# A change to a kernel

A Trainium2 kernel in Tile. Each change is traced through the code before it is run; then its result is given, and at the end why.

## The kernel

This version passes the check below. Parts that the changes do not touch are left out, as marked.

~~~python
import math
from contextlib import ExitStack
import concourse.bass as bass
import concourse.tile as tile
from concourse import mybir
from concourse.bass import ds
from concourse.masks import make_identity
from concourse._compat import with_exitstack
F32 = mybir.dt.float32
BF16 = mybir.dt.bfloat16
I32 = mybir.dt.int32
AF = mybir.ActivationFunctionType
ALU = mybir.AluOpType
AX = mybir.AxisListType
PSUM = bass.MemoryType.PSUM
DRAM = bass.MemoryType.DRAM
P = 128
KS = 19
NO_NODE = 1 << 20
MASKED = -1.0e30
FLOOR = -1.0e29
EPS = 1e-5
SLOPE = 0.2
# ... lines 24 to 30 stand in the diff
GP = 4
BUDGET = 8.5
STEP = 135
LEAD = 4
WIDE = 191
BITS = 6
OWN = 1024
# ... lines 38 to 40 left out
def nodes_before(e: int, mean: float) -> tuple[int, int]:
# ... lines 42 to 63 left out
):
    nc = tc.nc
    N, D = x.shape
    E = src.shape[0]
    L, R = w_rel.shape[0], w_rel.shape[1]
    KH = D // P
    NT = -(-N // P)
    BP = -(-E // (P * KS))
    EP = BP * KS
    NB = P * BP
    HX = D + 1
# ... lines 75 to 77 left out
    consts = ctx.enter_context(tc.tile_pool(name="consts", bufs=1))
    dram = ctx.enter_context(tc.tile_pool(name="dram", bufs=1, space=DRAM))
    accp = ctx.enter_context(tc.tile_pool(name="accp", bufs=1))
# ... lines 81 to 94 left out
    with tc.tile_pool(name="prep", bufs=1) as prep, \
            tc.tile_pool(name="prep_ps", bufs=1, space=PSUM) as prep_ps:
# ... lines 97 to 113 left out
        nc.vector.scalar_tensor_tensor(et[:, :, 0, :], src_s, float(R), typ_s,
                                       op0=ALU.mult, op1=ALU.add)
# ... lines 116 to 125 left out
        nc.vector.tensor_reduce(lo_b, dst_s, AX.X, ALU.min)
        nc.vector.tensor_reduce(hi_b, dst_s, AX.X, ALU.max)
# ... lines 128 to 135 left out
        shape = [P, NT, BP]
        over_t = lambda a: a.unsqueeze(1).to_broadcast(shape)
        over_b = lambda a: a.unsqueeze(2).to_broadcast(shape)
        has = prep.tile(shape, F32)
        key = prep.tile(shape, F32)
# ... lines 141 to 145 left out
        nc.vector.tensor_reduce(keys[:, 0:NT], key, AX.X, ALU.max)
        nc.vector.tensor_tensor(key, has, over_t(down), ALU.mult)
        nc.vector.tensor_reduce(keys[:, NT:2 * NT], key, AX.X, ALU.max)
# ... lines 149 to 152 left out
        nc.vector.tensor_reduce(k_max[:2 * NT, :], k_ps[:2 * NT, :], AX.X, ALU.max)
        r_ps = prep_ps.tile([P, P], F32)
        nc.tensor.transpose(r_ps, k_max.to_broadcast([P, P]), ident)
        lo_r = prep.tile([1, NT], F32)
        nc.vector.tensor_scalar(lo_r, r_ps[0:1, NT:2 * NT], -1.0, float(NB),
                                op0=ALU.mult, op1=ALU.add)
# ... lines 159 to 161 left out
        nc.vector.tensor_reduce(span_i, span_r, AX.X, ALU.max)
    span = nc.values_load(span_i, min_val=0, max_val=NB)
    acc = accp.tile([P, NT, D], F32)
    def windows(body):
        nc.vector.tensor_copy(first, first0)
        with tc.For_i(0, span, P):
            with tc.tile_pool(name="ewp", bufs=4) as ewp:
                for t in range(NT):
                    at = nc.sync.value_load(first[0:1, t:t + 1], min_val=0, max_val=NB)
                    ew = ewp.tile([P, 3 * KS], I32, name="ew")
                    nc.sync.dma_start(ew, etab[ds(at, P), :])
                    local = ewp.tile([P, KS], F32, name="local")
                    nc.vector.tensor_scalar(local, ew[:, 2 * KS:], float(-t * P), None,
                                            op0=ALU.add)
                    body(t, ew, local)
            nc.vector.tensor_scalar(first, first, float(P), float(NB), op0=ALU.add, op1=ALU.min)
    def gather(to: bass.AP, table: bass.AP, index: bass.AP):
        nc.gpsimd.indirect_dma_start(
            out=to, out_offset=None, in_=table,
            in_offset=bass.IndirectOffsetOnAxis(ap=index, axis=0))
    by_edge = [P, KS, P]
    nodes_b = iota_n.unsqueeze(1).to_broadcast(by_edge)
    def load_x(pool, ts: list[int]):
        xt = pool.tile([P, 4, D], F32, name="xt")
        if rows(ts[-1]) < P:
            nc.vector.memset(xt, 0.0)
            for i, t in enumerate(ts):
# ... lines 189 to 194 left out
    def normalized(pool, xt: bass.AP, n: int):
# ... lines 196 to 204 left out
        for i in range(n):
            nc.vector.tensor_scalar(xn[:, i, :], xt[:, i, :], mv[:, i, 0:1], rstd[:, i:i + 1],
                                    op0=ALU.subtract, op1=ALU.mult)
        return xn
    def relu_t(pool, ps_pool, a: bass.AP):
        pt = ps_pool.tile([P, KH, P], F32, name="pt", bufs=2)
        for k in range(KH):
            nc.tensor.transpose(pt[:, k, :], a[:, k * P:(k + 1) * P], ident)
        ht = pool.tile([P, KH, P], F32, name="ht")
        nc.scalar.activation(ht, pt, AF.Relu)
        return ht
    with tc.tile_pool(name="weights", bufs=2) as wp:
# ... lines 217 to 226 left out
        def transform(pool, ps_pool, t: int, ht: bass.AP, weights):
            wr, wo, bb = weights
            xs = pool.tile([P, R * D], F32, name="xs", bufs=1)
            for g in range(R // 2):
# ... lines 231 to 234 left out
                to = xs[:, 2 * g * D:(2 * g + 2) * D]
                if g % 2:
                    nc.scalar.copy(to, ps.rearrange("p r e -> p (r e)"))
                else:
                    nc.vector.tensor_copy(to, ps.rearrange("p r e -> p (r e)"))
# ... lines 240 to 245 left out
        with tc.tile_pool(name="tw", bufs=2) as tw, \
                tc.tile_pool(name="tps", bufs=2, space=PSUM) as tps:
            for ts in groups:
                xt = load_x(tw, ts)
                xn = normalized(tw, xt, len(ts))
                for i, t in enumerate(ts):
                    transform(tw, tps, t, relu_t(tw, tps, xn[:, i, :]), weights)
        for l in range(L):
            if l + 1 < L:
                weights = load_weights(l + 1)
            with tc.tile_pool(name="sw", bufs=2) as sw, \
                    tc.tile_pool(name="sps", bufs=2, space=PSUM) as sps:
                def add_messages(t: int, ew, local):
# ... lines 259 to 261 left out
                    hot = sw.tile(by_edge, F32, name="hot")
                    nc.vector.tensor_tensor(
                        hot, local.unsqueeze(2).to_broadcast(by_edge), nodes_b, ALU.is_equal)
                    ps = sps.tile([P, D], F32, name="agg")
                    for j in range(KS):
                        nc.tensor.matmul(ps, hot[:, j, :], msg[:, j, :],
# ... lines 268 to 281 left out
    for to, of in ((bv_s, bv), (wq_s, wq), (wk_s, wk)):
# ... lines 283 to 285 left out
    for to, of in ((bq_s, bq), (bk_s, bk)):
# ... lines 287 to 294 left out
    with tc.tile_pool(name="hw", bufs=3) as hw, \
# ... lines 296 to 318 left out
    with tc.tile_pool(name="aw", bufs=2) as aw, \
# ... lines 320 to 399 left out
):
# ... lines 401 to 403 left out
    L, R = w_rel.shape[0], w_rel.shape[1]
    KH = D // P
    HX = D + 1
    NT = -(-N // P)
    NG = E // GE
    REST = E - NG * GE
    KR = -(-math.ceil(REST * (1 - N / E) + 4) // P) if REST else 0
    NC = NG * GK + KR
    PB = GP * GK
    NB = -(-NC // PB)
    NW = -(-(NC - LAST) // CW) + 1
# ... lines 415 to 419 left out
    NA = -(-CW // PART)
    mean = NC * P / N
    near = [(nodes_before(P * k, mean)[0], nodes_before(P * k + P, mean)[1]) for k in range(PART)]
    far = [nodes_before(P * PART * a, mean) for a in range(NA)]
# ... lines 424 to 427 left out
    spans = {n: P if n > PART else P // 2 for n in ranges}
    for n in ranges:
        ranges_w[n][-1] = (ranges_w[n][-1][0], spans[n])
    LANES = far[-1][1] + near[-1][1]
    WMAX = R * max(b - a for a, b in near)
    WMAX_W = max(b - a for n in ranges for a, b in ranges_w[n])
# ... lines 434 to 436 left out
    keep = ctx.enter_context(tc.tile_pool(name="keep", bufs=1))
    dram = ctx.enter_context(tc.tile_pool(name="tables", bufs=1, space=DRAM))
# ... lines 439 to 448 left out
    src_t = keep.tile([P, NC], I32)
    seg = keep.tile([P, NC], F32)
    seg_p = keep.tile([P, NW], F32)
    loc = keep.tile([P, NC], F32)
    loc_p = keep.tile([P, NW], F32)
    own = keep.tile([P, NC], BF16)
# ... lines 455 to 457 left out
    part_i = keep.tile([1, NA, NW], I32)
# ... lines 459 to 468 left out
    raw_k = [[n // 2, n - 1][:2 if t < MORE else 1] for t, n in enumerate(sizes)]
    raws = ctx.enter_context(tc.tile_pool(name="raws", bufs=1, side="right")).tile(
        [P, NW, 1, D], F32)
    def gather_raw(to: bass.AP, t: int, j: int):
        c = first_c[t] + raw_k[t][j]
        nc.gpsimd.indirect_dma_start(
            out=to, out_offset=None, in_=x,
# ... lines 476 to 485 left out
    first = ctx.enter_context(ExitStack())
    first.enter_context(tc.manual_schedule())
    nw = first.enter_context(tc.tile_pool(name="nw", bufs=4))
    xts = []
    def load_x(eng):
# ... lines 491 to 495 left out
        else:
            nc.vector.memset(xt[:, len(ts) - 1, :], 0.0)
            for i, t in enumerate(ts):
                eng.dma_start(xt[:rows(t), i, :], x[t * P:t * P + rows(t), :])
        xts.append(xt)
# ... lines 501 to 523 left out
    def roots(g: int):
        n = len(groups[g])
        a, b_ = ready[g]
        if a is None:
# ... lines 528 to 533 left out
    def scales(g: int):
# ... lines 535 to 537 left out
        if mv is None:
# ... lines 539 to 560 left out
    def store(g: int):
# ... lines 562 to 567 left out
        else:
            for i, t in enumerate(ts):
                nc.sync.dma_start(tab[0][t * P:t * P + rows(t), :],
                                  hml[:rows(t), i].rearrange("p s d -> p (s d)"))
    def pass_on(g: int, work, budget: float):
# ... lines 573 to 594 left out
    with tc.tile_pool(name="prep", bufs=1) as prep, \
            tc.tile_pool(name="prep_ps", bufs=1, space=PSUM) as prep_ps, \
            tc.tile_pool(name="moves", bufs=1, space=PSUM) as mps:
        WL = WIDE + 2
        LB = NG // GP
        def load_edges(name: str, a: bass.AP, front: int, fill: int, eng):
# ... lines 601 to 603 left out
            def load(to: bass.AP, g: int, i: int, dims):
                at = a.offset + g * GE + i * STEP - LEAD
                eng.dma_start(to, bass.AP(tensor=a.tensor, offset=at, ap=dims))
# ... lines 607 to 634 left out
        for _ in range(2):
# ... lines 636 to 638 left out
        for _ in range(5):
# ... lines 640 to 643 left out
        for h in range(1, GP):
            nc.vector.tensor_scalar(t0, lane[:PB], h * GK - 0.5, -float(GK), op0=ALU.is_ge,
# ... lines 646 to 650 left out
        nc.vector.tensor_scalar(t0, place, GK - 1.5, float(MOVES + 1), op0=ALU.is_ge, op1=ALU.mult)
# ... lines 652 to 655 left out
        nc.vector.tensor_scalar(off, place, float(STEP - P), float(-LEAD - OWN), op0=ALU.mult,
                                op1=ALU.add)
        low = prep.tile([PB, NB], I32)
        nc.vector.tensor_scalar(low, first_d, off, None, op0=ALU.add)
# ... lines 660 to 662 left out
        lows_n = {}
        wides = {}
        for n in ranges:
            lows[n] = prep.tile([P, n], F32, name=f"lows{n}")
            lows_n[n] = keep.tile([P, n], F32, name=f"lows_n{n}")
            wides[n] = prep.tile([P, n], F32, name=f"wides{n}")
            for k, (lo, hi) in enumerate(ranges[n]):
# ... lines 670 to 675 stand in the diff
        nc.gpsimd.memset(zero_f, 0.0)
        nc.sync.dma_start(tab[0][N:N + P, :], zero)
        nc.sync.dma_start(hx[N:N + P, :], zero_f)
        low_f = prep.tile([PB, NB], F32)
        nc.vector.tensor_scalar_mul(low_f, low, float(R))
        diag = prep.tile([PB, NB, PB], F32)
        nc.vector.tensor_tensor(
            diag[:PB], ident[:PB, :PB].unsqueeze(1).to_broadcast([PB, NB, PB]),
            low_f[:PB].unsqueeze(2).to_broadcast([PB, NB, PB]), ALU.mult)
        low_b = prep.tile([P, NC], F32, name="low_b")
        flat = diag.rearrange("p b c -> p (b c)")
        for c0 in range(0, NC, 4 * PB):
            c1 = min(c0 + 4 * PB, NC)
            pb = prep_ps.tile([P, 4 * PB], F32, name="turn", bufs=3)
            nc.tensor.matmul(pb[:, :c1 - c0], ones[:PB], flat[:PB, c0:c1], start=True, stop=True)
            nc.vector.tensor_copy(low_b[:, c0:c1], pb[:, :c1 - c0])
# ... lines 692 to 697 left out
        nc.vector.tensor_tensor(dif, dst_r[:, :, 1:], dst_r[:, :, :WIDE + 1], ALU.subtract)
        ends = prep.tile([PB, NB, WIDE], I32)
        nc.gpsimd.tensor_tensor(ends, src_r[:, :, :WIDE], dst_r[:, :, :WIDE], ALU.subtract)
        nc.gpsimd.tensor_tensor(ends, ends, ends, ALU.add)
        nc.gpsimd.tensor_tensor(ends, ends, dif[:, :, 1:], ALU.add)
        nc.gpsimd.tensor_tensor(ends, ends, dif[:, :, :WIDE], ALU.mult)
        def compact(bs: slice):
            nb = bs.stop - bs.start
            step = 0.2 * nb
            nc.vector.tensor_tensor(ahead[:, bs], dst_r[:, bs, :WIDE],
                                    low[:, bs].unsqueeze(2).to_broadcast([PB, nb, WIDE]),
                                    ALU.subtract)
            yield step
            w = word[:, bs]
            nc.vector.scalar_tensor_tensor(w, ahead[:, bs], 8.0, typ_r[:, bs, :WIDE], op0=ALU.mult,
                                           op1=ALU.add)
            yield step
            nc.vector.scalar_tensor_tensor(nxt[:, bs], typ_r[:, bs, 1:WIDE + 1], 1.0,
                                           dif[:, bs, 1:], op0=ALU.add, op1=ALU.mult)
            yield step
            nc.vector.scalar_tensor_tensor(w, nxt[:, bs], 512.0, w, op0=ALU.mult, op1=ALU.add)
# ... lines 719 to 727 left out
            for part, m in ((slice(0, LEAD), not_first),
                            (slice(GE - (GK - 1) * STEP + LEAD, WIDE), not_last)):
                nc.vector.tensor_tensor(w[:, :, part], w[:, :, part], m.unsqueeze(2).to_broadcast(
                    [PB, nb, part.stop - part.start]), ALU.bitwise_and)
            if bs.stop > LB:
                past = some[:, LB, :]
                nc.vector.tensor_scalar(past, dst_r[:, LB, :WIDE], float(N), float(MOVES + 1),
                                        op0=ALU.is_ge, op1=ALU.mult)
                nc.vector.tensor_scalar_add(past, past, -1.0)
                nc.vector.tensor_tensor(word[:, LB, :], word[:, LB, :], past, ALU.bitwise_and)
# ... lines 738 to 740 left out
            for k in range(BITS):
                m = mps.tile([PB, 4, WIDE], I32, name="m")
                s_, n1 = 1 << k, n - (1 << k)
                nc.vector.tensor_scalar(m[:, :nb, :n1], w[:, :, s_:n], 28 - k, 31,
                                        op0=ALU.logical_shift_left, op1=ALU.arith_shift_right)
                nc.vector.copy_predicated(w[:, :, :n1], m[:, :nb, :n1], w[:, :, s_:n])
# ... lines 747 to 749 left out
        def unpack(bs: slice, name: str):
            shift, mask = {"src": (14, (1 << 13) - 1), "at": (0, (OWN + 63) * 8), "rel": (0, 7),
# ... lines 752 to 758 left out
        def turned(name: str, only: int | None = None):
            for b in range(0, NB, 4) if only is None else [only]:
                pt = prep_ps.tile([P, 4 * PB], F32, name="turn", bufs=3)
                c0, c1 = b * PB, min((b + 4) * PB, NC)
                for i in range(b, min(b + 4, NB)):
                    n = min(PB, NC - i * PB)
                    nc.tensor.transpose(pt[:, (i - b) * PB:(i - b) * PB + n],
                                        parts_f[name][:n, i, :], ident[:n, :n])
                yield pt[:, :c1 - c0], slice(c0, c1)
        def tables():
            dst_t = prep.tile([P, NC], F32)
            seg_t = prep.tile([P, NC], F32)
            for pt, cs in turned("at"):
                nc.vector.tensor_tensor(dst_t[:, cs], pt, low_b[:, cs], ALU.add)
            for pt, cs in turned("rel"):
                nc.vector.tensor_tensor(seg_t[:, cs], pt, dst_t[:, cs], ALU.add)
            yield 2.0
            for pt, cs in turned("own"):
                nc.scalar.copy(own[:, cs], pt)
            front = prep.tile([1, NW], F32)
            nc.vector.memset(front[:, 0:1], -1.0)
            for at, view, k in by_window(dst_t):
                nc.vector.tensor_scalar_mul(base[:, at], view[0:1, :, 0], 1.0 / R)
            for at, view in in_front(dst_t):
# ... lines 783 to 797 stand in the diff
            base_b = prep.tile([P, NW], F32)
            nc.vector.tensor_copy(base_b, b_ps[:, 0, :])
            seg_b = prep.tile([P, NA, NW], F32)
            nc.vector.tensor_scalar_mul(seg_b, b_ps, float(R))
            yield 1.5
            over = prep.tile([PB, NB, P], F32, name="part", bufs=2).rearrange("p b c -> p (b c)")[:, :NC]
            for (at, l_v, n), (_, d_v, _), (_, sg_v, _), (_, st_v, _), (_, o_v, _) in zip(
                    by_window(loc), by_window(dst_t), by_window(seg), by_window(seg_t),
                    by_window(over)):
                shape = [P, at.stop - at.start, n]
# ... lines 808 to 819 stand in the diff
                                        ALU.subtract)
                yield 1.5
            nc.vector.memset(loc_p[:, 0:1], -1.0)
            nc.vector.memset(seg_p[:, 0:1], -1.0)
            for at, view in in_front(dst_t):
                nc.vector.scalar_tensor_tensor(loc_p[:, at], view, 1.0 / R, base_b[:, at],
                                               op0=ALU.mult, op1=ALU.subtract)
            for at, view in in_front(seg_t):
                nc.vector.tensor_tensor(seg_p[:, at], view, seg_b[:, 0, at], ALU.subtract)
# ... lines 829 to 836 left out
            def at_most(a: bass.AP, most: float):
                v = next(vs)
                v = viol[:a.shape[0], v:v + 1]
                nc.vector.tensor_reduce(v, a, AX.X if len(a.shape) == 2 else AX.XY, ALU.max)
                nc.vector.tensor_scalar_add(v, v, -(most + 0.5))
            def at_least(a: bass.AP, least: float):
                v = next(vs)
                v = viol[:a.shape[0], v:v + 1]
                nc.vector.tensor_reduce(v, a, AX.X if len(a.shape) == 2 else AX.XY, ALU.min)
                nc.vector.tensor_scalar(v, v, -1.0, least - 0.5, op0=ALU.mult, op1=ALU.add)
# ... lines 847 to 849 left out
            at_most(over, -1.0)
            scr = prep.tile([P, NC], F32, name="low_b")
            nc.vector.scalar_tensor_tensor(scr, seg, float(-4 * OWN), seg, op0=ALU.is_gt, op1=ALU.mult)
            at_least(scr, 0.0)
# ... lines 854 to 860 left out
            for rows_, bs in ((PB, slice(0, LB)), (NG % GP * GK + KR, slice(LB, LB + 1))):
                at_least(ahead[:rows_, bs, 0], float(OWN))
                at_most(ahead[:rows_, bs, WIDE - 1], float(OWN + (1 << BITS) - 1))
            end = GE - 1 - (GK - 1) * STEP + LEAD
            for rows_, bs in ((PB, slice(0, LB)), (NG % GP * GK, slice(LB, LB + 1))):
                if rows_:
                    t_ = prep.tile([PB, NB], F32, name="t_", bufs=2)
                    nc.vector.tensor_scalar(t_[:rows_, bs], ahead[:rows_, bs, end], -1.0,
                                            float(OWN + end - (P - 1)), op0=ALU.mult, op1=ALU.add)
                    nc.vector.tensor_scalar(t_[:rows_, bs], t_[:rows_, bs], is_last[:rows_], None,
                                            op0=ALU.mult)
                    at_most(t_[:rows_, bs], 0.0)
# ... lines 873 to 881 stand in the diff
            row = prep.tile([1, NW], F32)
            nc.vector.tensor_sub(row[:, :NW - 1], base[:, 1:], base[:, :NW - 1])
            at_most(row[:, :NW - 1], float(P))
            at_most(base[:, 0:1], 0.0)
            at_most(base[:, NW - 2:NW - 1], float(N - P))
            at_most(base[:, NW - 1:NW], float(N - 1))
            at_least(base[:, NW - 1:NW], float(N - spans[LAST]))
            yield 2.5
            bad = prep.tile([P, 1], F32)
            nc.vector.tensor_reduce(bad, viol, AX.X, ALU.max)
            yield 0.2
            bad_ps = prep_ps.tile([P, P], F32)
            nc.tensor.transpose(bad_ps, bad.to_broadcast([P, P]), ident)
            yield 0.1
            bad_m = prep.tile([1, 1], F32)
            nc.vector.tensor_reduce(bad_m, bad_ps[0:1, :], AX.X, ALU.max)
# ... lines 898 to 905 left out
            nc.vector.tensor_scalar_min(lane_w, lane_w, float(N - 1))
            nc.vector.tensor_copy(last_c, lane_w)
            yield 0.4
        def index():
            for b in range(0, NB, 4):
# ... lines 911 to 914 left out
                for pt, cs in turned("src", b):
                    nc.vector.tensor_scalar_min(src_t[:, cs], pt, float(N - 1))
# ... lines 917 to 920 left out
            for name in ("at", "rel", "own"):
# ... lines 922 to 927 left out
        for _ in work:
            pass
    more = ctx.enter_context(tc.tile_pool(name="more", bufs=1, side="right")).tile(
# ... lines 931 to 938 left out
    def ordered_path():
        cst = path.enter_context(tc.tile_pool(name="cst", bufs=1))
        cps = path.enter_context(tc.tile_pool(name="cps", bufs=1, space=PSUM))
# ... lines 942 to 947 left out
        bs = path.enter_context(tc.tile_pool(name="bs", bufs=3))
        def gather(to: bass.AP, table: bass.AP, index: bass.AP, upto: int = N):
            nc.gpsimd.indirect_dma_start(
                out=to, out_offset=None, in_=table[:upto, :],
                in_offset=bass.IndirectOffsetOnAxis(ap=index, axis=0))
        def at_base(t: int, after: bass.AP):
            first = bs.tile([1, 1], I32, name="first")
            nc.vector.scalar_tensor_tensor(first, after[0:1, 0:1], 0.0, base[:, t:t + 1],
                                           op0=ALU.mult, op1=ALU.add)
            return nc.sync.value_load(first[0:1, 0:1], min_val=0,
                                      max_val=N - P if t < NW - 1 else N - 1)
        with ExitStack() as s:
            s.enter_context(tc.manual_schedule())
            wp = s.enter_context(tc.tile_pool(name="weights", bufs=1))
            mp = s.enter_context(tc.tile_pool(name="msgs", bufs=22))
            op = s.enter_context(tc.tile_pool(name="hots", bufs=2))
# ... lines 964 to 970 stand in the diff
            STEPS = UPTO + 3
            RAW = 6
            heads = []
            W_ROWS = KH * R + KH + 1
            spare = [raws[:, i, 0, :] for i in range((L - 1) * W_ROWS, NW)]
            for name in ("q", "k"):
                heads.append([spare.pop(), one.tile([P, 1], F32, name=f"b{name}"),
                              spare.pop(), one.tile([P, 1], F32, name=f"c{name}")])
            zeros = one.tile([P, KH, R, LANES - P], F32)
            nc.vector.memset(zeros, 0.0)
            ones_p = one.tile([P, P], F32)
            nc.vector.memset(ones_p, 1.0)
            ident_b = one.tile([P, P], BF16)
            nc.vector.tensor_copy(ident_b, ident)
            LATE = N - P
            EARLY = sizes[0] - 1
            parts_e = [range(a, min(a + PART, EARLY)) for a in range(0, EARLY, PART)]
            src_f = one.tile([P, EARLY], F32)
            nc.vector.tensor_scalar_add(src_f, src_t[:, :EARLY], float(-LATE))
            known = one.tile([P, EARLY], F32)
            nc.vector.tensor_single_scalar(known, src_f, -0.5, op=ALU.is_le)
            src_e = one.tile([P, EARLY], I32)
            nc.vector.tensor_tensor(src_e, src_t[:, :EARLY], known, ALU.mult)
            seg_e = one.tile([P, EARLY], F32)
# ... lines 995 to 1001 stand in the diff
                oh = mp.tile([P, 3, D], BF16, name="msg").rearrange("p s d -> p (s d)")
                oh = oh[:, :n * P].rearrange("p (k m) -> p k m", k=n)
                nc.vector.tensor_tensor(
                    oh, up[:, :P].unsqueeze(1).to_broadcast([P, n, P]),
                    src_f[:, k0:k1].unsqueeze(2).to_broadcast([P, n, P]), ALU.is_equal)
                hot = {}
                for j in range(0, n, 3):
                    js = range(j, min(j + 3, n))
                    width = R * max(hi - lo for lo, hi in ranges[sizes[0]][k0 + j:k0 + js.stop])
                    to = mp.tile([P, 3, D], BF16, name="msg")[:, :len(js), :width]
                    nc.vector.tensor_tensor(
                        to, up[:, :width].unsqueeze(1).to_broadcast([P, len(js), width]),
                        seg[:, k0 + j:k0 + js.stop].unsqueeze(2).to_broadcast([P, len(js), width]),
                        ALU.is_equal)
                    hot.update((i, to[:, i - j, :]) for i in js)
                bank = ops.tile([P, P * R // 2], F32, name="pl")
                for j, k in enumerate(ks):
                    lo, hi = ranges[sizes[0]][k]
                    nc.tensor.matmul(bank[:, R * lo:R * hi], oh[:, j, :], hot[j][:, :R * (hi - lo)],
                                     start=(j == 0), stop=(j == n - 1), skip_group_check=True)
                nc.scalar.copy(late[:, a, :R * hi], bank[:, :R * hi])
# ... lines 1023 to 1036 stand in the diff
            def load_weights(l: int):
                if l == 0:
                    wr = wp.tile([P, KH, R, D], F32, name="wr")
                    wo = wp.tile([P, KH, D], F32, name="wo")
                    bb = wp.tile([P, D], F32, name="bb")
                else:
                    i = (l - 1) * W_ROWS
                    wr = raws[:, i:i + KH * R, 0, :].rearrange("p (k r) d -> p k r d", k=KH)
# ... lines 1045 to 1052 left out
            def load_head():
                nc.sync.dma_start(wv_s, wv.rearrange("(k p) e -> p k e", p=P))
                nc.sync.dma_start(bv_s, rows_bcast(bv, D))
                for (w, b, _, _), w_of, b_of in zip(heads, (wq, wk), (bq, bk)):
                    nc.sync.dma_start(w, rows_bcast(w_of, D))
                    nc.sync.dma_start(b, rows_bcast(b_of, 1))
            def turn_heads():
                for w, b, u, c in heads:
# ... lines 1061 to 1063 left out
                    pt = ops.tile([P, P * R // 2], F32, name="pt")[:, :KH * P].rearrange(
                        "p (k f) -> p k f", k=KH)
                    for h in range(KH):
# ... lines 1067 to 1071 left out
                        nc.tensor.matmul(pt[:, h, :], ones_p, diag[:, h, :], start=(h == 0),
                                         stop=(h == KH - 1), skip_group_check=True)
                    nc.scalar.copy(u, pt.rearrange("p h f -> p (h f)"))
# ... lines 1075 to 1077 left out
            def norm_split(msg: bass.AP, xr: bass.AP):
# ... lines 1079 to 1083 left out
                nc.vector.tensor_scalar(v, v, mv[:, 0, 0:1], rstd[:, 0:1], op0=ALU.subtract,
# ... lines 1085 to 1087 left out
                nc.vector.scalar_tensor_tensor(v, v, 0.0, msg[:, 0, :], op0=ALU.max,
                                               op1=ALU.subtract)
# ... lines 1090 to 1093 left out
            def count_loops(t: int):
                n = sizes[t]
                c0 = first_c[t]
                width = max(hi - lo for lo, hi in ranges_w[n])
                rel = op.tile([P, CW], F32, name="rel")
                nc.vector.tensor_sub(rel[:, :n], loc[:, c0:c0 + n], lows_n[n])
                hot = op.tile([P, CW, WMAX_W], BF16, name="hot_n")
                nc.vector.tensor_tensor(
                    hot[:, :n, :width], up[:, :width].unsqueeze(1).to_broadcast([P, n, width]),
                    rel[:, :n].unsqueeze(2).to_broadcast([P, n, width]), ALU.is_equal)
                yield
                pl = ops.tile([P, P * R // 2], F32, name="pl")[:, :P]
                for k, (lo, hi) in enumerate(ranges_w[n]):
                    nc.tensor.matmul(pl[:, lo:hi], own[:, c0 + k:c0 + k + 1].to_broadcast([P, P]),
                                     hot[:, k, :hi - lo], start=(k == 0), stop=(k == n - 1),
                                     skip_group_check=True)
                    if k % 2:
                        yield
                nc.scalar.copy(loops[:, t, :spans[n]], pl[:, :spans[n]])
                yield
            def own_rows(t: int, xt: bass.AP, ag: bass.AP):
                m = spans[sizes[t]]
                x_t = rp.tile([P, KH, P], F32, name="x_t", bufs=2)
                pt = ops.tile([P, P * R // 2], F32, name="pt")[:, :KH * P].rearrange(
                        "p (k f) -> p k f", k=KH)
                for k in range(KH):
                    for i in range(3):
                        nc.tensor.matmul(pt[:, k, :m], xt[:m, i, k * P:(k + 1) * P],
                                         ident_b[:m, :m], start=(k == 0 and i == 0),
                                         stop=(k == KH - 1 and i == 2), skip_group_check=True)
                nc.scalar.copy(x_t[:, :, :m], pt[:, :, :m])
                if m == P:
                    nc.scalar.copy(ag[:, :, :, P:], zeros)
                yield x_t
                for r in range(R):
                    nc.vector.scalar_tensor_tensor(
                        ag[:, :, r, :m], loops[:, t, :m].unsqueeze(1).to_broadcast([P, KH, m]),
                        float(r + 1), x_t[:, :, :m], op0=ALU.is_equal, op1=ALU.mult)
                    if r % 3 == 2:
                        yield x_t
            def evacuate(bank, ag: bass.AP, at, m: int):
                to = ag[:, :, :, :m] if at is None else ag[:, :, :, ds(at, m)]
                nc.vector.tensor_tensor(
                    to, to, bank[:, :, :R * m].rearrange("p h (n r) -> p h r n", r=R), ALU.add)
            def finish(l: int, at, x_t: bass.AP, x0, ag: bass.AP, t: int):
                wr, wo, bb = weights[l]
                m = spans[sizes[t]]
                last = l + 1 == L
# ... lines 1142 to 1148 stand in the diff
                po = ops.tile([P, D], F32, name="po")
                done = 0
                for i in range(parts):
                    upto = len(todo) * (i + 1) // parts
                    for r, h in todo[done:upto]:
                        if r < R:
                            nc.tensor.matmul(po[:m], ag[:, h, r, :m], wr[:, h, r, :],
                                             start=(r == 0 and h == 0), stop=False,
                                             skip_group_check=True)
                        else:
                            nc.tensor.matmul(po[:m], x_t[:, h, :m], wo[:, h, :], start=False,
                                             stop=(h == KH - 1), skip_group_check=True)
# ... lines 1161 to 1164 left out
                if not last:
# ... lines 1166 to 1168 left out
                    nc.vector.scalar_tensor_tensor(v[:m], v[:m], 0.0, hml[:m, 0, :], op0=ALU.max,
                                                   op1=ALU.subtract)
# ... lines 1171 to 1173 left out
                    nc.sync.dma_start(tab[l + 1][ds(at, m), :],
# ... lines 1175 to 1177 left out
                nc.vector.scalar_tensor_tensor(x1[:m, 0, :], v[:m], 0.0, x0[:m], op0=ALU.max,
                                               op1=ALU.add)
                mv, rstd = moments(rp, x1, 1, m)
                nc.sync.dma_start(xa[ds(at, m), :], x1[:m, 0, :])
# ... lines 1182 to 1192 left out
                for c, (_, _, u, off) in enumerate(heads):
                    nc.vector.scalar_tensor_tensor(scr[:m], row[:m, :D], 1.0, u[:m], op0=ALU.mult,
                                                   op1=ALU.mult, accum_out=qk[:m, c:c + 1])
                    to = k_n[:m, t:t + 1] if c else row[:m, D:HX]
                    nc.vector.tensor_add(to, qk[:m, c:c + 1], off[:m])
                    if c == 0:
                        nc.sync.dma_start(hx[ds(at, m), :], row[:m])
            order = [(t, k) for t in range(NW) for k in range(sizes[t])]
            for _ in count_loops(0):
# ... lines 1202 to 1208 left out
            def make_hots():
                l, i = divmod(len(hots), NC)
# ... lines 1211 to 1222 left out
                width = R * max(hi - lo for lo, hi in ranges[sizes[t]][k:k + n])
                pair = op.tile([P, 2, WMAX], BF16, name="hots", bufs=5)
                nc.vector.tensor_tensor(
                    pair[:, :n, :width], up[:, :width].unsqueeze(1).to_broadcast([P, n, width]),
                    of[:, i:i + n].unsqueeze(2).to_broadcast([P, n, width]), ALU.is_equal)
                for j in range(n):
                    hots.append((pair[:, j, :], hot_p if j == 0 else None))
# ... lines 1230 to 1232 left out
            to_copy = []
            own_of = {}
            bank = part_at = ag = x0 = x_t = rows_of = counts = xl = ag_e = None
            def load_own(l: int, t: int):
                at = nc.sync.value_load(base_i[0:1, t:t + 1], min_val=0 if t < NW - 1 else LATE,
                                        max_val=N - P if t < NW - 1 else N - 1)
                xt = rp.tile([P, 3, D], BF16, name="xt", bufs=2)
                nc.sync.dma_start(xt.rearrange("p s d -> p (s d)"), tab[l][ds(at, P), :])
                own_of[l, t] = (at, xt)
            def add(bank, msg, hot, lo: int, hi: int, begin: bool):
                for h in range(KH):
# ... lines 1244 to 1250 stand in the diff
            for l in range(L):
                ahead = None
                for i, (t, k) in enumerate(order):
                    n = sizes[t]
                    final = t == NW - 1
                    lo, hi = ranges[n][k]
                    early = l > 0 and t == 0 and k < EARLY
                    if k == 0:
                        at, xt = own_of.pop((l, t))
                        ag = ap_.tile([P, KH, R, LANES], F32, name="ag")
                        rows_of = own_rows(t, xt, ag)
                        counts = in_hand
                        if l == 0 and t + 2 < NW:
                            in_hand = count_loops(t + 2)
                        if l == L - 1 and final:
                            x0 = spare.pop()
                            gather(x0, x, last_c)
                        if l == 0 and t in (NW - 16, NW - 8):
                            load_weights(1 if t == NW - 16 else 2)
# ... lines 1270 to 1276 stand in the diff
                        msg = mp.tile([P, 3, D], BF16, name="msg")
                        to = msg.rearrange("p s d -> p (s d)")
                        if early:
                            gather(to, tab[l], src_e[:, i:i + 1], LATE)
                        else:
                            gather(to, tab[l], src_t[:, i:i + 1])
                    if len(hots) < min(l * NC + i + AHEAD, L * NC):
                        make_hots()
                    hot, hot_p = hots[l * NC + i]
                    if hot_p is not None:
                        add(bank, ahead, hot_p, 0, R, True)
                    add(bank, msg, hot, R * lo, R * hi, k % PART == 0 and hot_p is None)
                    ahead = msg
                    for c in to_copy:
                        evacuate(*c)
                    to_copy = []
                    if k % PART == 0:
# ... lines 1294 to 1307 stand in the diff
                                raw_m[r] = op.tile([P, 3, D], BF16, name="raw_m", bufs=2)
                                made.append(norm_split(raw_m[r], raw_rows(t, j)))
                        for f in list(made):
                            if next(f, "done") == "done":
                                made.remove(f)
                        if k == CW - 4:
                            next(in_hand, None)
                        if k:
                            next(counts, None)
                    for _ in range(0 if k == 0 else 2 if final else 1):
                        x_t = next(rows_of, x_t)
                    for _ in range(2 if final or early else 1):
                        for f in list(unfinished):
                            if next(f, "done") == "done":
                                unfinished.remove(f)
                    if k == CW // 2 and (not final or l + 1 < L):
                        load_own(l + final, 0 if final else t + 1)
                    if l == L - 1 and t == 1 and k == CW // 2:
                        turn_heads()
                    if k == n - 1:
                        unfinished.append(finish(l, at, x_t, x0, ag, t))
            for c in to_copy:
                evacuate(*c)
            for f in unfinished:
                for _ in f:
                    pass
        with ExitStack() as s:
            mp = s.enter_context(tc.tile_pool(name="heads", bufs=48))
            ep = s.enter_context(tc.tile_pool(name="edges", bufs=6))
            cp = s.enter_context(tc.tile_pool(name="logits", bufs=2))
            rp = s.enter_context(tc.tile_pool(name="rows2", bufs=2))
            aps = s.enter_context(tc.tile_pool(name="aps", bufs=1, space=PSUM))
            NE = CW + 2
            ahead = None
            for t in range(NW):
                n, m = sizes[t], spans[sizes[t]]
                refs = [] if ahead is None else [(ahead, loc_p[:, t:t + 1])]
                for k in range(n):
# ... lines 1346 to 1348 left out
                    refs.append((msg, loc[:, c:c + 1]))
                ahead = refs[-1][0]
                mine = rp.tile([P, HX], F32, name="mine")
                refs.append((mine, lane))
# ... lines 1353 to 1359 left out
                for g, js in enumerate(chunks):
                    pq = aps.tile([P, 4, P], F32, name="pq", bufs=3)
                    for i, j in enumerate(js):
# ... lines 1363 to 1365 left out
                        if j == 0:
                            at = at_base(t, other)
                            xt = rp.tile([P, D], F32, name="xt")
                            nc.sync.dma_start(xt[:m], xa[ds(at, m), :])
                            nc.vector.tensor_add(xt[:m], xt[:m], bv_s[:m])
                            nc.sync.dma_start(mine, hx[ds(at, P), :])
# ... lines 1372 to 1376 left out
                    to = c_t[:m, js[0] * P:(js[-1] + 1) * P]
                    nc.scalar.activation(to, flat, AF.Identity, scale=SLOPE, bias=k2)
                    nc.vector.tensor_reduce(tops[:m, g:g + 1], flat, AX.X, ALU.max)
                    nc.vector.scalar_tensor_tensor(to, flat, k1, to, op0=ALU.add, op1=ALU.max)
                ng = len(chunks)
                top, m2, neg, tot, inv = (sm[:m, i:i + 1] for i in range(1, 6))
                nc.vector.tensor_reduce(top, tops[:m, :ng], AX.X, ALU.max)
                nc.vector.tensor_scalar(m2, top, SLOPE, k2, op0=ALU.mult, op1=ALU.add)
                nc.vector.scalar_tensor_tensor(neg, top, k1, m2, op0=ALU.add, op1=ALU.max)
# ... lines 1386 to 1389 left out
                for g, js in enumerate(chunks):
                    pe = aps.tile([P, 4, P], F32, name="pe", bufs=2)
                    for i, j in enumerate(js):
# ... lines 1393 to 1399 left out
                    for i, j in enumerate(js):
                        for h in range(KH):
                            nc.tensor.matmul(
                                pf[:, h, :m], refs[j][0][:, h * P:(h + 1) * P], ex[:, i, :m],
                                start=(j == 0 and h == 0),
                                stop=(j == len(refs) - 1 and h == KH - 1), skip_group_check=True)
# ... lines 1406 to 1414 left out
                nc.vector.scalar_tensor_tensor(y[:m], po[:m], inv, xt[:m], op0=ALU.mult,
                                               op1=ALU.add)
                if t < NW - 1:
                    nc.sync.dma_start(out[ds(at, m), :], y[:m])
# ... lines 1419 to 1432 left out
def kernel(**inputs):
# ... lines 1434 to 1440 left out
    for name in _INS:
# ... lines 1442 to 1445 left out
        args.append(nc.dram_tensor(f"in_{name}_dram", a.shape, _mybir.dt.from_np(a.dtype),
                                   kind="ExternalInput").ap())
    shape = inputs["x"].shape
    out = nc.dram_tensor("out_0_dram", shape, _mybir.dt.float32, kind="ExternalOutput").ap()
# ... lines 1450 to 1453 left out
~~~

## The check

Each version is built for the chip and then run in the instruction-level simulator with its race detector on. The run must end, and the outputs must be finite and agree with the reference within bounds. A version can fail by a data race, a semaphore race, a deadlock, NaN or inf, wrong values, a read of memory that it has not written, or a refusal by the build. The simulator fills memory that was never written with NaN and refuses most reads of bytes that still belong to an earlier tile. Tile gives a tile its slot at its first write; tiles of one tag take their slots in the order in which the code first writes them, while other ready work may be reordered; a deadlock over slots is found when the kernel is built.

## Change 1, to the kernel above

~~~diff
--- before.py
+++ after.py
@@ -24,7 +24,7 @@
 CW = 14
 LAST = 12
 MORE = 20
-PART = 5
+PART = 2
 SPREAD = 4.25
 GE = 4336
 GK = 32
@@ -670,6 +670,11 @@
                 nc.gpsimd.memset(lows[n][:, k:k + 1], float(R * lo))
                 nc.gpsimd.memset(lows_n[n][:, k:k + 1], float(ranges_w[n][k][0]))
                 nc.gpsimd.memset(wides[n][:, k:k + 1], float(R * (hi - lo)))
+        limits = []
+        for i in range(2):
+            limits.append(prep.tile([1, NA - 1], F32, name=f"limits{i}"))
+            for a in range(1, NA):
+                nc.gpsimd.memset(limits[i][:, a - 1:a], float(far[a][i]))
         zero = nw.tile([P, 3 * D], BF16, bufs=1)
         nc.gpsimd.memset(zero, 0.0)
         zero_f = nw.tile([P, HX], F32, bufs=1)
@@ -783,15 +788,22 @@
                 nc.vector.tensor_scalar_mul(front[:, at], view[0:1, :], 1.0 / R)
             nc.vector.tensor_copy(base_i, base)
             firsts = prep.tile([1, NA, NW], F32)
-            nc.vector.memset(firsts[:, 1:, NW - 1:], 0.0)
+            nc.vector.memset(firsts[:, -(-LAST // PART):, NW - 1:], 0.0)
             nc.vector.tensor_copy(firsts[:, 0, :], base)
             for at, view, k in by_window(dst_t):
-                for a in range(1, -(-k // PART)):
-                    nc.vector.tensor_scalar_mul(firsts[:, a, at], view[0:1, :, a * PART], 1.0 / R)
-            part_f = prep.tile([1, NA, NW], F32)
+                nc.vector.tensor_scalar_mul(firsts[:, 1:-(-k // PART), at],
+                                            view[0:1, :, PART::PART].rearrange("p w a -> p a w"),
+                                            1.0 / R)
+            part_f = prep.tile([P, NC], F32, name="low_b")[0:1, :NA * NW].rearrange(
+                "p (a w) -> p a w", a=NA)
             nc.vector.tensor_tensor(part_f, firsts, base.unsqueeze(1).to_broadcast([1, NA, NW]),
                                     ALU.subtract)
             nc.vector.tensor_copy(part_i, part_f)
+            past = []
+            for i, op in enumerate((ALU.min, ALU.max)):
+                past.append(prep.tile([1, NA - 1], F32, name=f"past{i}"))
+                nc.vector.tensor_reduce(past[i], part_f[:, 1:, :NW - 1], AX.X, op)
+                nc.vector.tensor_tensor(past[i], past[i], limits[i], ALU.subtract)
             b_ps = prep_ps.tile([P, NA, NW], F32)
             nc.tensor.matmul(b_ps.rearrange("p a w -> p (a w)"), ones[0:1],
                              firsts.rearrange("p a w -> p (a w)"), start=True, stop=True)
@@ -808,12 +820,14 @@
                 nc.vector.scalar_tensor_tensor(
                     l_v, d_v, 1.0 / R, base_b[:, at].unsqueeze(2).to_broadcast(shape),
                     op0=ALU.mult, op1=ALU.subtract)
-                for k in range(0, n, PART):
-                    z = min(k + PART, n)
-                    nc.vector.tensor_tensor(
-                        sg_v[:, :, k:z], st_v[:, :, k:z],
-                        seg_b[:, k // PART, at].unsqueeze(2).to_broadcast(shape[:2] + [z - k]),
-                        ALU.subtract)
+                for k, z, p in ((0, n - n % PART, PART), (n - n % PART, n, n % PART)):
+                    if p:
+                        a, b = k // PART, -(-z // PART)
+                        nc.vector.tensor_tensor(
+                            sg_v[:, :, k:z].rearrange("p w (a j) -> p w a j", j=p),
+                            st_v[:, :, k:z].rearrange("p w (a j) -> p w a j", j=p),
+                            seg_b[:, a:b, at].rearrange("p a w -> p w a").unsqueeze(3)
+                            .to_broadcast(shape[:2] + [b - a, p]), ALU.subtract)
                 nc.vector.tensor_tensor(sg_v, sg_v, lows[n].unsqueeze(1).to_broadcast(shape),
                                         ALU.subtract)
                 nc.vector.tensor_tensor(o_v, sg_v, wides[n].unsqueeze(1).to_broadcast(shape),
@@ -873,9 +887,8 @@
             if REST:
                 at_most(first_d[:, LB:LB + 1], float(N - (REST - KR * P)))
             yield 1.5
-            for a in range(1, NA):
-                at_least(part_f[:, a, :NW - 1], float(far[a][0]))
-                at_most(part_f[:, a, :NW - 1], float(far[a][1]))
+            at_least(past[0], 0.0)
+            at_most(past[1], 0.0)
             row = prep.tile([1, NW], F32)
             nc.vector.tensor_sub(row, front, base)
             at_most(row, -1.0)
@@ -964,7 +977,7 @@
             ap_ = s.enter_context(tc.tile_pool(name="aggs", bufs=2))
             rp = s.enter_context(tc.tile_pool(name="rows", bufs=1))
             one = s.enter_context(tc.tile_pool(name="ones", bufs=1))
-            gps = s.enter_context(tc.tile_pool(name="gps", bufs=2, space=PSUM))
+            gps = s.enter_context(tc.tile_pool(name="gps", bufs=4, space=PSUM))
             ops = s.enter_context(tc.tile_pool(name="ops", bufs=1, space=PSUM))
             AHEAD = 5
             FROM, UPTO = 2, CW - 3
@@ -995,7 +1008,8 @@
             nc.vector.scalar_tensor_tensor(seg_e, seg[:, :EARLY], 1e6, known, op0=ALU.add,
                                            op1=ALU.mult)
             nc.vector.tensor_scalar_add(seg_e, seg_e, -1e6)
-            late = one.tile([P, len(parts_e), P * R // 2], BF16)
+            late = one.tile([P, len(parts_e), R * near[-1][1]], BF16)
+            LATE_STEPS = -(-len(parts_e) // 3)
             def count_late(a: int):
                 ks = parts_e[a]
                 n, k0, k1 = len(ks), ks[0], ks[-1] + 1
@@ -1023,14 +1037,14 @@
             def add_late(a: int, xl, ag: bass.AP):
                 m = ranges[sizes[0]][parts_e[a][-1]][1]
                 at = None if a == 0 else part_of(0, a)
-                for h, name in zip(range(KH), ("pl", "pt")):
-                    bank = ops.tile([P, P * R // 2], F32, name=name)
+                bank = ops.tile([P, P * R // 2], F32, name=("pl", "pt")[a % 2])
+                bank = bank.rearrange("p (h c) -> p h c", h=KH)
+                for h in range(KH):
                     for s_ in range(3):
-                        nc.tensor.matmul(bank[:, :R * m], xl[:, s_, h * P:(h + 1) * P],
-                                         late[:, a, :R * m], start=(s_ == 0), stop=(s_ == 2))
-                    to = ag[:, h, :, :m] if at is None else ag[:, h, :, ds(at, m)]
-                    nc.vector.tensor_tensor(
-                        to, to, bank[:, :R * m].rearrange("p (n r) -> p r n", r=R), ALU.add)
+                        nc.tensor.matmul(bank[:, h, :R * m], xl[:, s_, h * P:(h + 1) * P],
+                                         late[:, a, :R * m], start=(h == 0 and s_ == 0),
+                                         stop=(h == KH - 1 and s_ == 2), skip_group_check=True)
+                evacuate(bank, ag, at, m)
             def part_of(t: int, a: int):
                 return nc.vector.value_load(part_i[0:1, a, t:t + 1], min_val=far[a][0],
                                             max_val=far[a][1])
@@ -1142,7 +1156,7 @@
                 if last and x0 is None:
                     x0 = rp.tile([P, D], F32, name="x0")
                     nc.sync.dma_start(x0, x[ds(at, P), :])
-                for _ in range(FROM if t or l == 0 else FROM + len(parts_e)):
+                for _ in range(FROM if t or l == 0 else FROM + LATE_STEPS):
                     yield
                 parts = UPTO - FROM
                 todo = [(r, h) for r in range(R) for h in range(KH)] + [(R, h) for h in range(KH)]
@@ -1244,7 +1258,7 @@
                     for s_ in range(3):
                         nc.tensor.matmul(
                             bank[:, h, lo:hi], msg[:, s_, h * P:(h + 1) * P],
-                            hot[:, :hi - lo], start=(begin and s_ == 0), stop=False,
+                            hot[:, :hi - lo], start=(begin and h == 0 and s_ == 0), stop=False,
                             skip_group_check=True)
             load_own(0, 0)
             load_weights(0)
@@ -1270,7 +1284,7 @@
                         if l == L - 1 and t == 0:
                             load_head()
                     if k % PART == 0:
-                        bank = gps.tile([P, KH, P * R // 2], F32, name="bank")
+                        bank = gps.tile([P, KH, P * R // 4], F32, name="bank")
                     if l == 0 and k in raw_k[t]:
                         msg = raw_m.pop(k)
                     else:
@@ -1294,14 +1308,16 @@
                         part_at = None if k == 0 else part_of(t, k // PART)
                     if k % PART == PART - 1 or k == n - 1:
                         to_copy.append((bank, ag, part_at, hi))
-                    if l == 0 and final and k % 3 == 1 and k // 3 < len(parts_e):
-                        count_late(k // 3)
+                    if l == 0 and final and k % 3 == 1:
+                        for a in range(k // 3 * 2, min(k // 3 * 2 + 2, len(parts_e))):
+                            count_late(a)
                     if l and t == 0 and k == n - 1:
                         xl = rp.tile([P, 3, D], BF16, name="xl")
                         nc.sync.dma_start(xl.rearrange("p s d -> p (s d)"), tab[l][LATE:N, :])
                         ag_e = ag
-                    if l and t == 1 and 0 <= k - FROM < len(parts_e):
-                        add_late(k - FROM, xl, ag_e)
+                    if l and t == 1 and 0 <= k - FROM < LATE_STEPS:
+                        for a in range((k - FROM) * 3, min((k - FROM) * 3 + 3, len(parts_e))):
+                            add_late(a, xl, ag_e)
                     if l == 0:
                         for j, r in enumerate(raw_k[t]):
                             if k == max(r - RAW, 0):
~~~

### Trace

1. Hunks in order.
- `PART` goes from 5 to 2. It feeds `NA`, `near`, `far`, `LANES`, `WMAX`, `parts_e` and every `k % PART` test.
- Two `limits` tiles are added in `prep`, filled by gpsimd memsets.
- `firsts` is filled by one stepped instruction per window group. `part_f` moves into tag `low_b`, and `past0`/`past1` hold the extremes.
- The `seg` subtraction becomes a 4-D form.
- The per-part checks become two checks on `past`.
- `gps` goes from 2 to 4 buffers.
- `late` is resized and `LATE_STEPS` is added.
- `add_late` puts both halves in one bank and calls `evacuate`.
- `finish` waits `FROM + LATE_STEPS` yields.
- `add` starts only at `h == 0`.
- `bank` shrinks to `P * R // 4` columns.
- The `count_late` and `add_late` calls are batched.

2. Sizes. `CW = 14` with `PART = 2` gives `NA = 7`, with parts starting at chunks 0, 2, 4, ..., 12. The code suggests KH=2 and D=256 (tags of `P * R // 2` columns, `g % 2` pairs), and R=8 (the factor 8.0 and the mask 7). The real shapes are not printed. A `bank` is then 2*256*4 = 2048 bytes, one PSUM bank. Four of them take the four banks that two 4096-byte tiles took. Space in PSUM closes.

3. Do both halves in one bank lose sums? The PSUM page of the Trainium skill says that a starting matmul clears the written bits of the whole bank on its quadrants. `start=(begin and h == 0 and s_ == 0)` clears once, before anything of this part is written. Half 1 then finds clear bits and overwrites, and its later terms add. With two starts half 0 would have lost its bits, so this form is the sound one. `add_late` does the same with `start=(h == 0 and s_ == 0)`. Closed.

4. `firsts` coverage. For k=14, `PART::PART` gives 2,4,...,12, six values, against `1:7`, six. For k=13 it also gives six and `1:7`. For the last window, k=12, it gives 2..10, five, against `1:6`; the memset begins at `-(-12 // 2)` = 6 and fills the one left. All of `firsts` is written before `part_f` reads it.

5. `part_f` in tag `low_b`. The printed reads of the old `low_b` end with `turned("at")`, before it. `scr` takes the slot later. Would `part_f` still be read after `scr`? The old checks did so; the new ones read `past`, reduced earlier. Closed on the printed lines.

6. The `seg` form, n=13: (0,12,2), then (12,13,1) with a=6, b=7. Operands have three free dimensions, as has the `evacuate` operand `p h r n`. Element j of part a gets `seg_b[a]`, which is right. The signs of `at_least(past[0], 0.0)` and `at_most(past[1], 0.0)` match the old bounds.

7. Late parts. With `EARLY` = 13 there are seven. In the last window `k % 3 == 1` meets k=1,4,7,10, giving parts 0-1, 2-3, 4-5, 6. `LATE_STEPS` = 3, so `add_late` runs at t=1, k=2,3,4 on 0-2, 3-5, 6. `finish` of window 0 gets its first next at t=1, k=0 and passes its five yields at k=5. That order holds.

8. When does `evacuate` first touch a fresh `ag`, now that a part ends at k=1? The accumulator tile is made at k=0: `ag = ap_.tile(...)` and `rows_of = own_rows(t, xt, ag)`. Nothing is written then, as a generator runs only on `next`. `evacuate` does `nc.vector.tensor_tensor(to, to, bank..., ALU.add)`, so it reads `ag` over all KH and all R. The only printed initial writes of lanes below P are in `own_rows`.

9. Trips for l=0, t=0, in code order within one trip: `add`, then `for c in to_copy: evacuate(*c)`, then the append to `to_copy`, then `for _ in range(0 if k == 0 else 2 if final else 1): x_t = next(rows_of, x_t)`.
- k=0: `to_copy` is empty and there are zero nexts.
- k=1: `k % PART == PART - 1` is true, so (bank, ag, None, hi) is appended. One next runs: transposes, `x_t`, `nc.scalar.copy(ag[:, :, :, P:], zeros)`, then the first `yield x_t`. Only lanes P and up are written.
- k=2: `evacuate` runs before this trip's next. It reads `ag[:, :, :, :m]` with m about 20, relations 0 to 7. None is written.
- After that read, k=2's next writes r=0,1,2, k=3's writes r=3,4,5 and k=4's writes r=6,7.

10. Does something else defend it? With `PART` 5 the first append is at k=4 and the first evacuation at k=5. Nexts at k=1,2,3,4 have by then written everything, so the old order had exactly enough trips. The diff does not alter the `range(...)` of nexts or the body of `own_rows`. Both print without a gap, and the trips around them are printed through the diff. The block is under `tc.manual_schedule()`, and dependency tracking follows traced order anyway: it cannot place a later-coded write ahead of an earlier-coded read.

11. Consequence. On the very first window the add reads bytes of a new `aggs` tile that no instruction has written for this tile. They are untouched memory or leftovers of an earlier tile, such as one from the closed `prep` pool. Afterwards the `scalar_tensor_tensor` with `op0=ALU.is_equal, op1=ALU.mult` overwrites `ag[:, :, r, :m]`, so the first part's sum would also be lost, and the second part's for r=6,7 (evacuated at k=4 before that trip's next). Wrong values would therefore follow if the read went through, and NaN in the low lanes would mostly be overwritten.

12. The last window takes two nexts per trip. At k=1 it does x_t and r=0..2; at k=2 the evacuation still precedes r=3..7. It fails the same way.

13. Weighing. The bank packing, the table forms and the late batching hold on the printed lines. The read of `ag` before `own_rows` fills it is certain on every schedule and in every window. It comes before any output compare. The forecast is a refused read of unwritten or earlier-tile bytes, with wrong values second and NaN third.

Verdict before the run: it reads memory that it has not written, or goes out of bounds (chance of passing: 4 in 100).

### Result

The version read memory that it had not written, or went out of bounds.

~~~text
RuntimeError: Attempt to read data for sbuf tensor ag_1275 (id: 182) accessed memory that's potentially conflicting with
  - dif_341 (line 697, id: 55)
  - ahead_342 (line 698, id: 56)
  - low_b_797 (line 865, id: 101)
~~~

## Trying a fix

Steps 8 to 12 found this. `ag_1275` is the accumulator that the first `evacuate` reads; `dif_341`, `ahead_342` and `low_b_797` (line 865, `scr`) are tiles of the closed `prep`. All four advances of `own_rows` must run at k=1; this also mends the last window.

~~~diff
--- before.py
+++ after.py
@@ -1331,5 +1331,5 @@
                         if k:
                             next(counts, None)
-                    for _ in range(0 if k == 0 else 2 if final else 1):
+                    for _ in range(2 + R // 3 if k == 1 else 0):
                         x_t = next(rows_of, x_t)
                     for _ in range(2 if final or early else 1):
~~~

With R=8, four advances at k=1 write every relation and the lanes from P up before the evacuation at k=2. `xt` was loaded a window earlier and `loops` is complete by then, so no input is missing, and no tile or bank is added. The remaining risk is a hidden second fault: columns of the packed bank that no chunk covers, or a bound in the late parts. Chance of passing: 82 in 100.

The patched version passed the check.

The run confirms that filling the low lanes before k=2 closes the read, and the patch cures the fault, though it was not run on a chip. It gives up spreading `own_rows` over the trips. "must run at k=1" is too strong: holding back the entries of `to_copy` that add into the new `ag` until its generator ends should also do. The last entry of the window before may not be held back with them, since in most windows `finish` reads its `ag` from k=2 on. "a window earlier" is loose: `xt` is loaded at `k == CW // 2` of the window before, and for the very first window by `load_own(0, 0)` ahead of the loops. That `loops` is complete rests partly on left-out lines, likely those that set `in_hand`.

## Why change 1 failed

The deciding rule is the checker's, as stated with the check: it refuses most reads of bytes that still belong to an earlier tile. With `PART = 5` the first evacuation came at k=5, after the last relation write at k=4. By the code a chip would be harmed too (not run): the later `op0=ALU.is_equal, op1=ALU.mult` writes overwrite the sum already added, so messages are lost.

The trace in hindsight. Step 9 decided it, by setting the trips of `own_rows` against `to_copy`; step 10 recounted why `PART` 5 had been safe. The result confirms step 11's guess that the bytes came from the closed `prep` pool. R=8 and D=256 in step 2, `EARLY` = 13 in step 7 (`sizes[0]` is not printed) and "m about 20" in step 9 were guesses; the ordering of part 0 does not need D, `EARLY` or m. The lost sums of step 11 are the same fault, which the patched version no longer has. Its pass also settles the bank packing, the `firsts` coverage, the `low_b` reuse and the late batching for the simulator only.

To carry over. When a grouping constant such as `PART` shrinks, recount the trip of the first in-place add into a fresh accumulator against the generator steps that write its first values, in code order within the trip.
